# A change to a kernel

A Trainium2 kernel in raw Bass. Each change is traced through the code before it is run; then its result is given, and at the end why.

## The inputs

From the reference program:

~~~python
kernel_name = 'mk_flamingo_gated_d1_seqx_r4_b26ce0'
~~~

The reference program's inputs, by name, type and shape:

~~~text
x: float32 [32, 256, 256]
ctx_512: float32 [32, 77, 128]
g_xattn: float32 [1]
g_ffn: float32 [1]
L0_xattn_Wq: float32 [256, 256]
L0_xattn_bq: float32 [256]
L0_xattn_Wk: float32 [128, 256]
L0_xattn_bk: float32 [256]
L0_xattn_Wv: float32 [128, 256]
L0_xattn_bv: float32 [256]
L0_xattn_Wo: float32 [256, 256]
L0_xattn_bo: float32 [256]
L0_ffn_router: float32 [256, 8]
L0_ffn_experts_gate: float32 [8, 256, 128]
L0_ffn_experts_up: float32 [8, 256, 128]
L0_ffn_experts_down: float32 [8, 128, 256]
L0_ffn_shared_gate: float32 [256, 256]
L0_ffn_shared_up: float32 [256, 256]
L0_ffn_shared_down: float32 [256, 256]
~~~

## The kernel

This version passes the check below. Parts that the changes do not touch are left out, as marked.

~~~python
from contextlib import ExitStack
import concourse.bass as bass
from concourse import mybir
F32 = mybir.dt.float32
F32R = mybir.dt.float32r
U32 = mybir.dt.uint32
ALU = mybir.AluOpType
ACT = mybir.ActivationFunctionType
AX = mybir.AxisListType
P = 128
B, S, D = 32, 256, 256
LK, DC = 77, 128
HEADS, DK = 16, 16
NG, HPG = 4, 4
GW = HPG * LK
LE = LK + LK % 2
NB = -(-GW // P)
REST = GW - (NB - 1) * P
TPB = S // P
KD = D // P
E, DE, DS = 8, 128, 256
NCH = DS // P + E
NSH = DS // P
FW = NCH * P
PAIR = 2 * S
TPP = PAIR // P
NPAIR = B * S // PAIR
EPS = 1e-5
PEEL = 5
N_SMALL = 10
SCALE = DK ** -0.5
class Step:
    def __init__(self, k, off):
        self.k, self.off = k, off
    @property
    def index(self):
        return self.k * 2 + self.off
    @property
    def parity(self):
        return self.off % 2
    def plus(self, n):
        return Step(self.k, self.off + n)
    def count(self, per, n):
        return self.k * (2 * per) + (per * self.off + n)
def reach(eng, sem, step, per, n):
    if isinstance(step.k, int):
        if step.count(per, n) > 0:
            eng.wait_ge(sem, step.count(per, n))
    else:
        assert per * step.off + n > 0, "a register may hold zero"
        eng.wait_ge(sem, step.count(per, n))
def landed(eng, sems, step, n=1):
    value = step.k * (16 * n) + (step.off // 2 + 1) * (16 * n)
    if isinstance(step.k, int):
        if value > 0:
            eng.wait_ge(sems[step.parity], value)
    else:
        assert step.off // 2 + 1 > 0, "a register may hold zero"
        eng.wait_ge(sems[step.parity], value)
def f32(ap):
    return ap.bitcast(F32)
def build(nc, x, ctx_in, g_xattn, g_ffn, Wq, bq, Wk, bk, Wv, bv, Wo, bo, router,
          e_gate, e_up, e_down, s_gate, s_up, s_down, ident_in, mask_in, iota_in, out):
    with ExitStack() as ctx:
        def sb(name, shape, dt=F32):
            return ctx.enter_context(nc.sbuf_tensor(name, shape, dt))
        def sem(name):
            return ctx.enter_context(nc.semaphore(name))
# ... lines 69 to 97 left out
        xT = sb("xT", [P, 2, KD, S], F32R)
        cT = sb("cT", [P, 2, 2, NB * P], F32R)
        qf = sb("qf", [P, KD, S])
        qst = sb("qst", [P, NG, S], F32R)
        kt = sb("kt", [P, NG, LK])
        kt2 = sb("kt2", [P, 2, NG, LK], F32R)
        kbd = sb("kbd", [P, 2, NG, LK, HPG], F32R)
        vm = sb("vm", [P, NB * NG, HPG, DK])
        vbd = sb("vbd", [P, NB * NG, 2, HPG * DK], F32R)
        pr = sb("pr", [P, 2, TPB, NG, GW])
        mx = sb("mx", [P, 2, HEADS // 2])
        den = sb("den", [P, TPB, HEADS])
        rden = sb("rden", [P, TPB, HEADS])
        pT = sb("pT", [P, 2, NB * NG, S], F32R)
        otmp = sb("otmp", [64, KD, 2 * S])
        of = sb("of", [P, KD, S])
# ... lines 114 to 117 left out
        def over_pr(*dims):
            n = 1
            for d in dims:
                n *= d
            taken[0] += n
            flat = pr[:].rearrange("p a t g n -> p (a t g n)")[:, taken[0] - n:taken[0]]
            names = "abc"[:len(dims)]
            return flat.rearrange(f"p ({' '.join(names)}) -> p {' '.join(names)}", **dict(zip(names, dims))) \
                if len(dims) > 1 else flat
        x1p = over_pr(2, TPP, D)
        xh2 = over_pr(TPP, D)
# ... lines 129 to 131 left out
        top = over_pr(TPP, 8)
        topi = over_pr(TPP, 8).bitcast(U32)
        topf = over_pr(TPP, 8)
        ex = over_pr(TPP, E)
        hot = over_pr(2, TPP, E)
        esum = over_pr(TPP)
        einv = over_pr(TPP)
        coef = over_pr(2, TPP, E)
        h2 = pT[:].rearrange("p a b c -> p (a b c)")[:, 0:4 * PAIR].rearrange("p (a b c) -> p a b c", a=2, b=2)
        psS = ctx.enter_context(nc.psum_tensor("psS", [P, 4, 512], F32))
        psT = ctx.enter_context(nc.psum_tensor("psT", [P, 2, 512], F32))
        psM = ctx.enter_context(nc.psum_tensor("psM", [P, 2, 512], F32))
        x1_dram = nc.dram_tensor("x1_scratch", (B * S, D), F32, kind="Internal").ap()
        (w_in, w_hi, w_lo, w_zero, w_gain, w_bias, w_bvwo) = map(sem, (
            "w_in", "w_hi", "w_lo", "w_zero", "w_gain", "w_bias", "w_bvwo"))
        w_stage = [sem("w_stage0"), sem("w_stage1")]
        a_x = [sem("a_in0"), sem("a_in1")]
        a_res = [sem("a_res0"), sem("a_res1")]
        a_st = [sem("a_st0"), sem("a_st1")]
        (a_stat, a_mv, a_eps, a_rstd, a_xh, a_xTp, a_xThi, a_xTlo, a_cTp, a_cThi, a_cTlo, a_q, a_qf, a_qhi,
         a_qlo, a_k, a_kt, a_kthi, a_ktlo, a_kbhi, a_kblo, a_s, a_mx, a_sub, a_exp, a_den, a_rden, a_pn,
         a_pTp, a_pThi, a_pTlo, a_o, a_otmp, a_of, a_ohi, a_olo, a_v, a_vm, a_vhi, a_vlo, a_wo,
         a_xb, a_x1) = [sem("a_" + n) for n in (
            "stat mv eps rstd xh xTp xThi xTlo cTp cThi cTlo q qf qhi qlo k kt kthi ktlo kbhi kblo s mx "
            "sub exp den rden pn pTp pThi pTlo o otmp of ohi olo v vm vhi vlo wo xb x1").split()]
# ... lines 157 to 165 left out
        rows = lambda w: w.rearrange("(k p) n -> p k n", p=P)
        one = lambda t, i: t[:, i].rearrange("p a b -> p (a b)") if len(t.shape) == 4 else t[:, i]
        jobs = [([(rows(Wq), 0, (KD, D))], lambda i: one(wq, i), KD * D),
                ([(Wk.rearrange("p (g n) -> p g n", g=NG), 64 * r, (NG, P, 64)) for r in range(2)],
                 lambda i: one(wk, i), NG * P),
                ([(Wv, 0, None)], lambda i: wv[:, i], D),
                ([(rows(Wo), 0, (KD, D))], lambda i: one(wo, i), KD * D),
                ([(rows(router), 0, (KD, E))], lambda i: wr[:, i, :, 0:E], KD * E)]
        for w_s, w_e, target in ((s_gate, e_gate, wg), (s_up, e_up, wu)):
            for k in range(KD):
                jobs.append(([(w_s[k * P:(k + 1) * P, :], 0, None),
                              (w_e[:, k * P:(k + 1) * P, :].rearrange("e p d -> p e d"), DS, (E, DE))],
                             lambda i, k=k, target=target: target[:, i, k, :], FW))
        for h in range(2):
            n0, n1 = (0, 5) if h == 0 else (5, NCH)
            parts = ([(rows(s_down), 0, (NSH, D))] if h == 0 else [])
            m0 = NSH if h == 0 else n0
            parts.append((e_down[m0 - NSH:n1 - NSH].rearrange("e p d -> p e d"), (m0 - n0) * D, (n1 - m0, D)))
            jobs.append((parts, lambda i, n0=n0, n1=n1: wd[:, i, n0:n1, :].rearrange("p a b -> p (a b)"),
                         (n1 - n0) * D))
        def staged(n):
            parts, target, width = jobs[n]
            v = stage[n % 2][:, 0:width]
            return v.rearrange("p (a b) -> p a b", a=KD) if n == 4 else v
        job_parts = [sum(len(j[0]) for j in jobs[n % 2:n + 1:2]) for n in range(len(jobs))]
        @block.sync
        def _(sp):
            def load_x(b):
                reach(sp, a_xh, b, 1, -1)
                reach(sp, a_cTp, b, 1, -1)
                sp.dma_start(xin[:, b.parity], x[b.index].rearrange("(t p) d -> p t d", p=P)
                             ).then_inc(a_x[b.parity], 16)
                sp.dma_start(cin[:, b.parity], ctx_in[b.index]).then_inc(a_x[b.parity], 16)
            def load_res(b):
                reach(sp, a_xb, b, 1, -1)
                sp.dma_start(xres[:, b.parity], x[b.index].rearrange("(t p) d -> p t d", p=P)
                             ).then_inc(a_res[b.parity], 16)
            def store_x1(b):
                reach(sp, a_x1, b, 1, 1)
                sp.dma_start(x1_dram[bass.ds(b.index * S, S), :].rearrange("(t p) d -> p t d", p=P),
                             x1b[:, b.parity]).then_inc(a_st[b.parity], 16)
            def load_x1(p):
                landed(sp, b_st, p.plus(-2))
                sp.dma_start(x1p[:, p.parity],
                             x1_dram[bass.ds(p.index * PAIR, PAIR), :].rearrange("(t p) d -> p t d", p=P)
                             ).then_inc(b_x[p.parity], 16)
            def store_out(p):
                reach(sp, b_acc, p, NCH - NSH + 1, NCH - NSH + 1)
                sp.dma_start(out[bass.ds(p.index * PAIR, PAIR), :].rearrange("(t p) d -> p t d", p=P),
                             x1p[:, p.parity]).then_inc(b_st[p.parity], 16)
# ... lines 216 to 226 left out
            for n, (parts, target, width) in enumerate(jobs):
                if n >= 2:
                    sp.wait_ge(w_lo, n - 1)
                for src, at, dims in parts:
# ... lines 231 to 233 left out
                    elif len(dims) == 2:
                        dst = dst[:, at:at + dims[0] * dims[1]].rearrange("p (a b) -> p a b", a=dims[0])
                    else:
                        dst = dst[:, 0:dims[0] * dims[1]].rearrange("p (a b) -> p a b", a=dims[0])[
                            :, :, at:at + dims[2]]
                    sp.dma_start(dst, src).then_inc(w_stage[n % 2], 16)
            load_x(Step(0, 1))
            def iteration(i):
                last = isinstance(i.k, int)
                if not last or i.off + 2 < B:
                    load_x(i.plus(2))
                if not last or 1 <= i.off <= B:
                    load_res(i.plus(-1))
                if not last or i.off >= 2:
                    store_x1(i.plus(-2))
            for i in range(PEEL):
# ... lines 250 to 260 left out
            with sp.Fori(0, (NPAIR - 2) // 2) as k:
                for off in (1, 2):
                    load_x1(Step(k, off + 1))
                    store_out(Step(k, off))
            store_out(Step(0, NPAIR - 1))
            landed(sp, b_st, Step(0, NPAIR - 2))
            landed(sp, b_st, Step(0, NPAIR - 1))
        @block.tensor
        def _(pe):
            mm = nc.tensor.matmul
            def scores(i, steps):
                for s in steps:
                    t, hh = s // 2, s % 2
                    if s == 0:
                        reach(pe, a_qhi, i, 1, 1)
                        reach(pe, a_qlo, i, 2, 2)
                        reach(pe, a_kbhi, i, 1, 1)
                        reach(pe, a_kblo, i, 1, 1)
                    reach(pe, a_sub, i, 4, s - 1)
                    for g2 in range(2):
                        g = 2 * hh + g2
                        for part in range(2):
                            last = mm(psS[:, 2 * (s % 2) + g2, 0:GW], qst[:, g, t * P:(t + 1) * P],
                                      kbd[:, part, g].rearrange("p k j -> p (k j)"),
                                      start=(part == 0), stop=(part == 1))
                    last.then_inc(a_s, 1)
            def out_proj(i):
                reach(pe, a_ohi, i, 1, 1)
                reach(pe, a_olo, i, 1, 1)
                reach(pe, a_pTlo, i, 6, 6)
                for t in range(TPB):
                    n = 0
                    for m in range(KD):
                        for a, w in ((0, 0), (0, 1), (1, 0)):
                            last = mm(psT[:, 1, t * D:(t + 1) * D], oT[:, a, m, t * P:(t + 1) * P],
                                      wo[:, w, m, :], start=(n == 0), stop=(n == 5))
                            n += 1
                last.then_inc(a_wo, 1)
            def turn_x(b):
                reach(pe, a_xh, b, 1, 1)
                reach(pe, a_otmp, b, 1, -2)
                reach(pe, a_of, b, 1, -2)
                for k in range(KD):
                    for t in range(TPB):
                        last = nc.tensor.transpose(psM[:, 0, k * S + t * P:k * S + (t + 1) * P],
                                                   xh[:, t, k * P:(k + 1) * P], ident[:])
                last.then_inc(a_xTp, 1)
                landed(pe, a_x, b, 2)
                nc.tensor.transpose(psM[:, 1, 0:LK], cin[:, b.parity], ident[0:LK, 0:LK]).then_inc(a_cTp, 1)
            def queries(b):
                reach(pe, a_xThi, b, 1, 1)
                reach(pe, a_xTlo, b, 1, 1)
                for m in range(KD):
                    n = 0
                    for k in range(KD):
                        for w, a in ((0, 0), (1, 0), (0, 1)):
                            last = mm(psM[:, 0, m * S:(m + 1) * S], wq[:, w, k, m * P:(m + 1) * P],
                                      xT[:, a, k, :], start=(n == 0), stop=(n == 5))
                            n += 1
                last.then_inc(a_q, 1)
            def keys(b):
                reach(pe, a_cThi, b, 1, 1)
                reach(pe, a_cTlo, b, 1, 1)
                for g in range(NG):
                    for n, (w, a) in enumerate(((0, 0), (1, 0), (0, 1))):
                        last = mm(psM[:, 1, g * LE:(g + 1) * LE], wk[:, w, g, :], cT[:, b.parity, a, 0:LE * HPG:HPG],
                                  start=(n == 0), stop=(n == 2))
                last.then_inc(a_k, 1)
            def values(b):
                reach(pe, a_cThi, b, 1, 1)
                reach(pe, a_cTlo, b, 1, 1)
                reach(pe, a_pTlo, b.plus(-1), 6, 6)
                for blk in range(NB):
                    for n, (a, w) in enumerate(((0, 0), (0, 1), (1, 0))):
                        last = mm(psT[:, blk // 2, (blk % 2) * D:(blk % 2 + 1) * D],
                                  cT[:, b.parity, a, blk * P:(blk + 1) * P], wv[:, w, :], start=(n == 0), stop=(n == 2))
                last.then_inc(a_v, 1)
            def turn_p(b, steps):
                for s in steps:
                    t, blk = s // NB, s % NB
                    rows_of = P if blk < NB - 1 else REST
                    if blk == 0:
                        reach(pe, a_pn, b, 2, t + 1)
                    if s == 0:
                        reach(pe, a_vm, b, 1, 1)
                    if s == 1:
                        reach(pe, a_x1, b, 1, 0)
                    if s >= 2 and blk < NB - 1:
                        reach(pe, a_pTlo, b, 6, s - 1)
                    for g in range(NG):
                        if blk == NB - 2 and g == NG - 1:
                            reach(pe, a_pTlo, b, 6, s)
                        last = nc.tensor.transpose(psT[0:rows_of, s % 2, g * P:(g + 1) * P],
                                                   pr[:, b.parity, t, g, blk * P:blk * P + rows_of], ident[:])
                    last.then_inc(a_pTp, 1)
            def attend(b):
                reach(pe, a_pThi, b, 6, 6)
                reach(pe, a_pTlo, b, 6, 6)
                reach(pe, a_vhi, b, 1, 1)
                reach(pe, a_vlo, b, 1, 1)
                for g in range(NG):
                    n = 0
                    for blk in range(NB):
                        for part in range(2):
                            last = mm(psM[:, g // 2, (g % 2) * S:(g % 2 + 1) * S],
                                      vbd[:, blk * NG + g].rearrange("p a b -> p (a b)"),
                                      pT[:, part, blk * NG + g, :], start=(n == 0), stop=(n == 2 * NB - 1))
                            n += 1
                last.then_inc(a_o, 1)
            def iteration(i):
                inner = not isinstance(i.k, int)
                now, nxt = inner or i.off < B, inner or i.off + 1 < B
                past, out_of = inner or 1 <= i.off <= B, inner or i.off >= 2
                if now:
                    scores(i, (0, 1))
                if nxt:
                    turn_x(i.plus(1))
                if out_of:
                    out_proj(i.plus(-2))
                if past:
                    turn_p(i.plus(-1), (0, 1))
                if now:
                    scores(i, (2,))
                if nxt:
                    queries(i.plus(1))
                if past:
                    turn_p(i.plus(-1), (2,))
                if now:
                    scores(i, (3,))
                if nxt:
                    keys(i.plus(1))
                if past:
                    turn_p(i.plus(-1), (3, 4, 5))
                    read = i.plus(1) if nxt else Step(0, B - 1)
                    reach(pe, a_qf, read, 1, 1)
                    reach(pe, a_kt, read, 1, 1)
                    attend(i.plus(-1))
                if now:
                    values(i)
            pe.wait_ge(w_lo, 2)
            pe.wait_ge(w_hi, 2)
            pe.wait_ge(w_in, 16 * N_SMALL)
            pe.wait_ge(w_lo, len(jobs))
            pe.wait_ge(w_bias, 2)
            n = 0
            for m in range(KD):
                for a, w in ((0, 0), (0, 1), (1, 0)):
                    last = mm(psT[:, 0, 0:D], bv_b[:, a, m, :], wo[:, w, m, :], start=(n == 0), stop=(n == 5))
                    n += 1
            last.then_inc(w_bvwo, 1)
# ... lines 411 to 420 left out
            def transposes(p):
                reach(pe, b_xh, p, 1, 1)
                reach(pe, b_lg, p, 1, 0)
                for k in range(KD):
                    for t in range(TPP):
                        last = nc.tensor.transpose(psM[:, k, t * P:(t + 1) * P],
                                                   xh2[:, t, k * P:(k + 1) * P], ident[:])
                    last.then_inc(b_xTp, 1)
            def route(p):
                reach(pe, b_xThi, p, 2, 2)
                reach(pe, b_xTlo, p, 2, 2)
                n = 0
                for k in range(KD):
                    for w, a in ((0, 0), (1, 0), (0, 1)):
                        last = mm(psM[:, 0, :], wr[:, w, k, :], x2T[:, p.parity, a, k, :],
                                  start=(n == 0), stop=(n == 5))
                        n += 1
                last.then_inc(b_lgp, 1)
            def route_back(p):
                if isinstance(p.k, int):
                    reach(pe, b_lgT, p, 1, 1)
                for t in range(TPP):
                    last = nc.tensor.transpose(psM[:, 1, t * E:(t + 1) * E], lgT[:, t * P:(t + 1) * P],
                                               ident[0:E, 0:E])
                last.then_inc(b_lgt, 1)
            def gate_up(p, m):
                c = m % 2
                reach(pe, b_h, p, NCH, m - 1)
                for w2, base, done in ((wg, 0, b_g), (wu, 1, b_u)):
                    n = 0
                    for k in range(KD):
                        for w, a in ((0, 0), (1, 0), (0, 1)):
                            last = mm(psS[:, 2 * c + base, :], w2[:, w, k, m * P:(m + 1) * P],
                                      x2T[:, p.parity, a, k, :], start=(n == 0), stop=(n == 5))
                            n += 1
                    last.then_inc(done, 1)
            def down(p, m, ahead=False):
# ... lines 458 to 474 left out
                last.then_inc(b_y, 1)
            def pair(p, prep, nxt):
                for m in range(NCH):
                    if m + 1 < NCH:
# ... lines 479 to 498 left out
        def _(act):
# ... lines 500 to 506 left out
            def front_x(b):
                reach(act, a_xTp, b, 1, 1)
                reach(act, a_q, b, 1, 0)
                nc.scalar.copy(xT[:, 0].rearrange("p a b -> p (a b)"), psM[:, 0, :]).then_inc(a_xThi, 1)
                reach(act, a_cTp, b, 1, 1)
                reach(act, a_v, b, 1, -1)
                nc.scalar.copy(cT[:, b.parity, 0, 0:GW].rearrange("p (k j) -> p k j", j=HPG),
                               psM[:, 1, 0:LK].unsqueeze(2).broadcast_to([P, LK, HPG])).then_inc(a_cThi, 1)
            def front_q(b):
                reach(act, a_q, b, 1, 1)
                reach(act, a_qlo, b, 2, 0)
                for m in range(KD):
                    last = nc.scalar.activation(qf[:, m, :], psM[:, 0, m * S:(m + 1) * S], ACT.Identity,
                                                bias=bq_c[:, m:m + 1])
                last.then_inc(a_qf, 1)
            def front_qhi(b):
                reach(act, a_s, b, 4, 0)
                reach(act, a_qf, b, 1, 1)
                for r in range(2):
                    rs = slice(64 * r, 64 * r + 64)
                    last = nc.scalar.copy(qst[rs, r::2, :], qf[rs, :, :])
                last.then_inc(a_qhi, 1)
            def front_k(b):
                reach(act, a_kt, b, 1, 1)
                reach(act, a_kbhi, b, 1, 0)
                nc.scalar.copy(kt2[:, 0], kt[:]).then_inc(a_kthi, 1)
            def front_kb(b):
                reach(act, a_ktlo, b, 1, 1)
                reach(act, a_s, b, 4, 0)
                for j in range(HPG):
                    last = nc.scalar.activation(kbd[:, 1, :, :, j], f32(kt2[:, 1]), ACT.Copy,
                                                scale=mask[:, 0, j:j + 1])
                last.then_inc(a_kblo, 1)
            def exps(i, s):
                t, hh = s // 2, s % 2
                reach(act, a_sub, i, 4, s + 1)
                v = pr[:, i.parity, t, 2 * hh:2 * hh + 2, :]
                nc.scalar.activation(v, v, ACT.Exp, scale=SCALE).then_inc(a_exp, 1)
            def turned(b, steps):
                for s in steps:
                    t, blk = s // NB, s % NB
                    rs = slice(0, P if blk < NB - 1 else REST)
                    reach(act, a_pTp, b, 6, s + 1)
                    if s == 0:
                        reach(act, a_o, b, 1, 0)
                    nc.scalar.copy(pT[rs, 0, NG * blk:NG * (blk + 1), t * P:(t + 1) * P],
                                   psT[rs, s % 2, :].rearrange("p (g n) -> p g n", g=NG)).then_inc(a_pThi, 1)
            def attended(b):
                reach(act, a_o, b, 1, 1)
                reach(act, a_of, b, 1, 0)
                nc.scalar.copy(otmp[:], psM[64:P, :, :]).then_inc(a_otmp, 1)
            def attend_hi(b):
                reach(act, a_of, b, 1, 1)
                reach(act, a_wo, b, 1, 0)
                nc.scalar.copy(oT[:, 0], of[:]).then_inc(a_ohi, 1)
            def values(b):
                reach(act, a_vm, b, 1, 1)
                reach(act, a_o, b, 1, 0)
                nc.scalar.copy(vbd[:, :, 0, :], vm[:].rearrange("p a j d -> p a (j d)")).then_inc(a_vhi, 1)
            def iteration(i):
                inner = not isinstance(i.k, int)
                now, nxt, past = inner or i.off < B, inner or i.off + 1 < B, inner or 1 <= i.off <= B
                if now:
                    exps(i, 0)
                    exps(i, 1)
                if nxt:
                    front_x(i.plus(1))
                if past:
                    turned(i.plus(-1), (0, 1))
                if now:
                    exps(i, 2)
                if nxt:
                    front_q(i.plus(1))
                if past:
                    turned(i.plus(-1), (2,))
                if now:
                    exps(i, 3)
                if nxt:
                    front_k(i.plus(1))
                if past:
                    turned(i.plus(-1), (3,))
                if nxt:
                    front_qhi(i.plus(1))
                    front_kb(i.plus(1))
                if past:
                    turned(i.plus(-1), (4, 5))
                    attended(i.plus(-1))
                if now:
                    values(i)
                if past:
                    attend_hi(i.plus(-1))
            act.wait_ge(w_zero, 5)
            front_x(Step(0, 0))
            front_q(Step(0, 0))
            front_k(Step(0, 0))
            front_qhi(Step(0, 0))
            front_kb(Step(0, 0))
            for i in range(PEEL):
                iteration(Step(0, i))
            with act.Fori(0, (B - 3 - PEEL) // 2) as k:
                iteration(Step(k, PEEL))
                iteration(Step(k, PEEL + 1))
            for i in range(B - 3, B + 2):
                iteration(Step(0, i))
            def hi(p):
                for k in range(KD):
                    reach(act, b_xTp, p, 2, k + 1)
                    nc.scalar.copy(x2T[:, p.parity, 0, k, :], psM[:, k, :]).then_inc(b_xThi, 1)
            def logits(p):
                reach(act, b_lgp, p, 1, 1)
                reach(act, b_lgt, p, 1, 0)
                nc.scalar.copy(lgT[:], psM[0:E, 0, :]).then_inc(b_lgT, 1)
            def exp(p):
                reach(act, b_sub, p, 1, 1)
                nc.scalar.activation(ex[:], ex[:], ACT.Exp).then_inc(b_exp, 1)
            def chunk(p, m):
                reach(act, b_g, p, NCH, m + 1)
                reach(act, b_h, p, NCH, m - 1)
                nc.scalar.activation(sil[m % 2], psS[:, 2 * (m % 2), :], ACT.Silu).then_inc(b_sil, 1)
                reach(act, b_h, p, NCH, m + 1)
                reach(act, b_y, p, NCH, m - 1)
                nc.scalar.copy(h2[:, m % 2, 0, :], hf[:, m % 2, :]).then_inc(b_hhi, 1)
            def pair(p, prep):
                for m in range(NCH):
                    chunk(p, m)
                    if prep and m == 4:
                        hi(p.plus(1))
                    if prep and m == 5:
                        logits(p.plus(1))
                    if prep and m == 7:
                        exp(p.plus(1))
            hi(Step(0, 0))
# ... lines 639 to 646 left out
        def _(dve):
            V = nc.vector
# ... lines 649 to 658 left out
            def stats_of(b, src, done):
                for t in range(TPB):
                    V.bn_stats(stats[:, t, :], src[:, t, :]).then_inc(a_stat, 1)
                reach(dve, a_stat, b, TPB, TPB)
                V.memset(gate[:, 0:1], 0.0)
                for t in range(TPB):
                    last = V.bn_aggr(mv[:, t, :], stats[:, t, :])
                last.then_inc(done, 1)
            def norm_stats(b):
                landed(dve, a_x, b, 2)
                stats_of(b, xin[:, b.parity], a_mv)
            def norm(b):
                reach(dve, a_rstd, b, 1, 1)
                reach(dve, a_mv, b, 1, 1)
                reach(dve, a_xTp, b, 1, 0)
                for t in range(TPB):
                    last = V.tensor_scalar(xh[:, t, :], xin[:, b.parity, t, :], mv[:, t, 0:1], rstd[:, t:t + 1],
                                           ALU.subtract, ALU.mult)
                last.then_inc(a_xh, 1)
            def split_weights():
                for n, (parts, target, width) in enumerate(jobs):
                    dve.wait_ge(w_hi, n + 1)
                    V.tensor_tensor(target(1), staged(n), f32(target(0)), ALU.subtract
                                    ).then_inc(w_lo, 1)
                dve.wait_ge(w_lo, len(jobs))
            def shift(i, s):
                t, hh = s // 2, s % 2
                reach(dve, a_s, i, 4, s + 1)
                bank = psS[:, 2 * (s % 2):2 * (s % 2) + 2, 0:GW]
                reach(dve, a_sub, i, 4, s - 1)
                V.tensor_reduce(mx[:, s % 2, :], bank.rearrange("p g (k j) -> p g j k", j=HPG), AX.X, ALU.max
                                ).then_inc(a_mx, 1)
                reach(dve, a_mx, i, 4, s + 1)
                if s == 0:
                    reach(dve, a_pTp, i, 6, -6)
                V.tensor_tensor(
                    pr[:, i.parity, t, 2 * hh:2 * hh + 2, :].rearrange("p g (k j) -> p g k j", j=HPG),
                    bank.rearrange("p g (k j) -> p g k j", j=HPG),
                    mx[:, s % 2, :].rearrange("p (g j) -> p g j", g=2).unsqueeze(2).broadcast_to([P, 2, LK, HPG]),
                    ALU.subtract).then_inc(a_sub, 1)
            def sums(i, t):
                reach(dve, a_exp, i, 4, 2 * t + 2)
                reach(dve, a_rden, i, 2, t - 1)
                V.tensor_reduce(den[:, t, :], pr[:, i.parity, t].rearrange("p g (k j) -> p g j k", j=HPG),
                                AX.X, ALU.add).then_inc(a_den, 1)
                reach(dve, a_den, i, 2, t + 1)
                reach(dve, a_pn, i, 2, t - 1)
                V.reciprocal(rden[:, t, :], den[:, t, :]).then_inc(a_rden, 1)
            def residual(i):
                reach(dve, a_wo, i, 1, 1)
                reach(dve, a_xb, i, 1, 1)
                landed(dve, a_st, i.plus(-2))
                V.scalar_tensor_tensor(x1b[:, i.parity].rearrange("p a b -> p (a b)"), psT[:, 1, :],
                                       gains[:, 2:3], xbias[:].rearrange("p a b -> p (a b)"),
                                       ALU.mult, ALU.add).then_inc(a_x1, 1)
            def front(b):
                reach(dve, a_xThi, b, 1, 1)
                V.tensor_tensor(xT[:, 1].rearrange("p a b -> p (a b)"), psM[:, 0, :],
                                f32(xT[:, 0]).rearrange("p a b -> p (a b)"), ALU.subtract).then_inc(a_xTlo, 1)
                reach(dve, a_cThi, b, 1, 1)
                V.tensor_tensor(cT[:, b.parity, 1, 0:GW].rearrange("p (k j) -> p k j", j=HPG),
                                psM[:, 1, 0:LK].unsqueeze(2).broadcast_to([P, LK, HPG]),
                                f32(cT[:, b.parity, 0, 0:GW]).rearrange("p (k j) -> p k j", j=HPG), ALU.subtract
                                ).then_inc(a_cTlo, 1)
            def front_k(b):
                reach(dve, a_k, b, 1, 1)
                reach(dve, a_kthi, b, 1, 0)
                reach(dve, a_ktlo, b, 1, 0)
                V.tensor_tensor(kt[:], psM[:, 1, 0:NG * LE].rearrange("p (g k) -> p g k", g=NG)[:, :, 0:LK],
                                bk_c[:].unsqueeze(2).broadcast_to([P, NG, LK]), ALU.add).then_inc(a_kt, 1)
                reach(dve, a_kthi, b, 1, 1)
                reach(dve, a_kt, b, 1, 1)
                reach(dve, a_kblo, b, 1, 0)
                V.tensor_tensor(kt2[:, 1], kt[:], f32(kt2[:, 0]), ALU.subtract).then_inc(a_ktlo, 1)
            def turned(b, steps):
                for s in steps:
                    t, blk = s // NB, s % NB
                    rs = slice(0, P if blk < NB - 1 else REST)
                    reach(dve, a_pThi, b, 6, s + 1)
                    V.tensor_tensor(pT[rs, 1, NG * blk:NG * (blk + 1), t * P:(t + 1) * P],
                                    psT[rs, s % 2, :].rearrange("p (g n) -> p g n", g=NG),
                                    f32(pT[rs, 0, NG * blk:NG * (blk + 1), t * P:(t + 1) * P]), ALU.subtract
                                    ).then_inc(a_pTlo, 1)
            def attended(b):
                reach(dve, a_otmp, b, 1, 1)
                reach(dve, a_ohi, b, 1, 0)
                reach(dve, a_olo, b, 1, 0)
                for r in range(2):
                    last = V.tensor_tensor(of[64 * r:64 * r + 64, :, :], psM[0:64, :, r * S:(r + 1) * S],
                                           otmp[:, :, r * S:(r + 1) * S], ALU.add)
                last.then_inc(a_of, 1)
            def values(b):
                reach(dve, a_v, b, 1, 1)
                reach(dve, a_vlo, b, 1, 0)
                V.tensor_tensor(vm[:], psT[:].rearrange("p a b -> p (a b)")[:, 0:NB * D].rearrange(
                                    "p (a j d) -> p a j d", j=HPG, d=DK),
                                mask[:, 1].unsqueeze(1).unsqueeze(3).broadcast_to([P, NB * NG, HPG, DK]), ALU.mult
                                ).then_inc(a_vm, 1)
            def iteration(i):
                inner = not isinstance(i.k, int)
                now, nxt = inner or i.off < B, inner or i.off + 1 < B
                past, out_of = inner or 1 <= i.off <= B, inner or i.off >= 2
                after = inner or i.off + 2 < B
                if now:
                    shift(i, 0)
                    shift(i, 1)
                if nxt:
                    front(i.plus(1))
                if out_of:
                    residual(i.plus(-2))
                if past:
                    turned(i.plus(-1), (0,))
                if now:
                    shift(i, 2)
                if past:
                    turned(i.plus(-1), (1,))
                if now:
                    shift(i, 3)
                if past:
                    turned(i.plus(-1), (2,))
                if nxt:
                    front_k(i.plus(1))
                if past:
                    turned(i.plus(-1), (3,))
                if now:
                    sums(i, 0)
                if past:
                    turned(i.plus(-1), (4,))
                if now:
                    sums(i, 1)
                if past:
                    turned(i.plus(-1), (5,))
                if after:
                    norm_stats(i.plus(2))
                if past:
                    attended(i.plus(-1))
                if after:
                    norm(i.plus(2))
                if now:
                    values(i)
            norm_stats(Step(0, 0))
            norm(Step(0, 0))
            split_weights()
            dve.wait_ge(w_zero, 5)
            dve.wait_ge(w_gain, 1)
            dve.wait_ge(w_bvwo, 1)
            V.tensor_tensor(bo_g[:], psT[:, 0, 0:D], bo_g[:], ALU.add).then_inc(w_bias, 1)
            dve.wait_ge(w_bias, 3)
            V.tensor_scalar(bo_g[:], bo_g[:], gains[:, 2:3], None, ALU.mult).then_inc(w_bias, 1)
            front(Step(0, 0))
            norm_stats(Step(0, 1))
            front_k(Step(0, 0))
            norm(Step(0, 1))
# ... lines 812 to 818 left out
            def stats2(p):
                landed(dve, b_x, p)
                for t in range(TPP):
                    V.bn_stats(stats[:, t, :], x1p[:, p.parity, t, :]).then_inc(b_stat, 1)
                reach(dve, b_stat, p, TPP, TPP)
                V.memset(gate[:, 1:2], 0.0)
                for t in range(TPP):
                    last = V.bn_aggr(mv[:, t, :], stats[:, t, :])
                last.then_inc(b_mv, 1)
            def norm2(p):
                reach(dve, b_rstd, p, 1, 1)
                reach(dve, b_mv, p, 1, 1)
                reach(dve, b_xTp, p, 2, 0)
                for t in range(TPP):
                    last = V.tensor_scalar(xh2[:, t, :], x1p[:, p.parity, t, :], mv[:, t, 0:1], rstd[:, t:t + 1],
                                           ALU.subtract, ALU.mult)
                last.then_inc(b_xh, 1)
            def lo(p):
                for k in range(KD):
                    reach(dve, b_xThi, p, 2, k + 1)
                    V.tensor_tensor(x2T[:, p.parity, 1, k, :], psM[:, k, :], f32(x2T[:, p.parity, 0, k, :]),
                                    ALU.subtract).then_inc(b_xTlo, 1)
            def top2(p):
                reach(dve, b_lgt, p, 1, 1)
                V.tensor_copy(lg[:], psM[:, 1, 0:TPP * E].rearrange("p (t e) -> p t e", t=TPP)).then_inc(b_lg, 1)
                reach(dve, b_lg, p, 1, 1)
                V.memset(gate[:, 2:3], 0.0)
# ... lines 846 to 862 left out
            def coefs(p):
# ... lines 864 to 875 left out
                reach(dve, b_cf, p, 2, 1)
                V.tensor_scalar(coef[:, p.parity], ex[:], gains[:, 3:4], None, ALU.mult).then_inc(b_cf, 1)
            def hidden(p, m):
                c = m % 2
                reach(dve, b_sil, p, NCH, m + 1)
                reach(dve, b_u, p, NCH, m + 1)
                reach(dve, b_hlo, p, NCH, m - 1)
                V.tensor_tensor(hf[:, c, :], psS[:, 2 * c + 1, :], sil[c], ALU.mult).then_inc(b_h, 1)
                reach(dve, b_hhi, p, NCH, m + 1)
                V.tensor_tensor(h2[:, c, 1, :], hf[:, c, :], f32(h2[:, c, 0, :]), ALU.subtract
                                ).then_inc(b_hlo, 1)
            def add_up(p, m):
# ... lines 888 to 901 left out
                last.then_inc(b_acc, 1)
            def pair(p, prep, nxt):
                for m in range(NCH):
                    if m + 1 < NCH:
                        hidden(p, m + 1)
                    elif nxt:
                        hidden(p.plus(1), 0)
                    add_up(p, m)
                    if prep and m == 1:
                        stats2(p.plus(1))
                    if prep and m == 2:
                        norm2(p.plus(1))
                    if prep and m == 3:
                        lo(p.plus(1))
                    if prep and m == 5:
                        top2(p.plus(1))
                    if prep and m == 7:
                        coefs(p.plus(1))
            stats2(Step(0, 0))
# ... lines 921 to 931 left out
        def _(pool):
            G = nc.gpsimd
            def inv_std(step, n, mv_done, eps_done, rstd_done):
                reach(pool, mv_done, step, 1, 1)
                G.tensor_tensor(rstd[:, 0:n], mv[:, 0:n, 1], eps[:, 0:n], ALU.add).then_inc(eps_done, 1)
                reach(pool, eps_done, step, 1, 1)
                G.tensor_tensor(rstd[:, 0:n], rstd[:, 0:n], half_neg[:, 0:n], ALU.pow).then_inc(rstd_done, 1)
            def normalise(i, t):
                reach(pool, a_rden, i, 2, t + 1)
                for g2 in range(0, NG, 2):
                    v = pr[:, i.parity, t, g2:g2 + 2].rearrange("p g (k j) -> p g k j", j=HPG)
                    last = G.tensor_tensor(v, v, rden[:, t, HPG * g2:HPG * (g2 + 2)].rearrange("p (g j) -> p g j", g=2
                                           ).unsqueeze(2).broadcast_to([P, 2, LK, HPG]), ALU.mult)
                last.then_inc(a_pn, 1)
            def bias(b):
                landed(pool, a_res, b)
                reach(pool, a_x1, b, 1, 0)
                G.tensor_tensor(xbias[:], xres[:, b.parity], bo_g[:].unsqueeze(1).broadcast_to([P, TPB, D]),
                                ALU.add).then_inc(a_xb, 1)
            def front(b):
                reach(pool, a_qhi, b, 1, 1)
                reach(pool, a_s, b, 4, 0)
                reach(pool, a_pn, b, 2, -1)
                for r in range(2):
                    rs, ro = slice(64 * r, 64 * r + 64), slice(64 * (1 - r), 64 * (1 - r) + 64)
                    G.tensor_tensor(qst[ro, r::2, :], qf[rs, :, :], f32(qst[rs, r::2, :]), ALU.subtract
                                    ).then_inc(a_qlo, 1)
                    reach(pool, a_qlo, b, 2, r + 1)
                reach(pool, a_kthi, b, 1, 1)
                G.tensor_tensor(kbd[:, 0].rearrange("p g k j -> p (g k) j"),
                                f32(kt2[:, 0]).rearrange("p g k -> p (g k)").unsqueeze(2).broadcast_to([P, NG * LK, HPG]),
                                mask[:, 0].unsqueeze(1).broadcast_to([P, NG * LK, HPG]), ALU.mult
                                ).then_inc(a_kbhi, 1)
            def attend(b):
                reach(pool, a_ohi, b, 1, 1)
                G.tensor_tensor(oT[:, 1], of[:], f32(oT[:, 0]), ALU.subtract).then_inc(a_olo, 1)
            def values(b):
                reach(pool, a_vhi, b, 1, 1)
                G.tensor_tensor(vbd[:, :, 1, :], vm[:].rearrange("p a j d -> p a (j d)"), f32(vbd[:, :, 0, :]),
                                ALU.subtract).then_inc(a_vlo, 1)
            def iteration(i):
                inner = not isinstance(i.k, int)
                now, nxt = inner or i.off < B, inner or i.off + 1 < B
                past, out_of = inner or 1 <= i.off <= B, inner or i.off >= 2
                if out_of:
                    bias(i.plus(-2))
                if now:
                    normalise(i, 0)
                if nxt:
                    front(i.plus(1))
                if inner or i.off + 2 < B:
                    inv_std(i.plus(2), TPB, a_mv, a_eps, a_rstd)
                if now:
                    normalise(i, 1)
                if past:
                    attend(i.plus(-1))
                if now:
                    values(i)
            pool.wait_ge(w_zero, 3)
            inv_std(Step(0, 0), TPB, a_mv, a_eps, a_rstd)
            front(Step(0, 0))
            inv_std(Step(0, 1), TPB, a_mv, a_eps, a_rstd)
            pool.wait_ge(w_bias, 4)
            for i in range(PEEL):
                iteration(Step(0, i))
            with pool.Fori(0, (B - 3 - PEEL) // 2) as k:
                iteration(Step(k, PEEL))
                iteration(Step(k, PEEL + 1))
            for i in range(B - 3, B + 2):
                iteration(Step(0, i))
            inv_std(Step(0, 0), TPP, b_mv, b_eps, b_rstd)
            inv_std(Step(0, 1), TPP, b_mv, b_eps, b_rstd)
            with pool.Fori(0, (NPAIR - 2) // 2) as k:
                inv_std(Step(k, 2), TPP, b_mv, b_eps, b_rstd)
                inv_std(Step(k, 3), TPP, b_mv, b_eps, b_rstd)
_INS = ['x', 'ctx_512', 'g_xattn', 'g_ffn', 'L0_xattn_Wq', 'L0_xattn_bq', 'L0_xattn_Wk', 'L0_xattn_bk',
# ... lines 1008 to 1010 left out
def kernel(**inputs):
# ... lines 1012 to 1016 left out
    arrays["ident"] = np.eye(P, dtype=np.float32)
    row = np.arange(P)[:, None]
    arrays["head_masks"] = np.stack([row % (HPG * DK) // DK == np.arange(HPG), row % HPG == np.arange(HPG)],
                                    1).astype(np.float32)
    arrays["expert_numbers"] = np.tile(np.arange(E, dtype=np.float32), (P, 1))
    args = [nc.dram_tensor("in_" + n, a.shape, mybir.dt.from_np(a.dtype), kind="ExternalInput").ap()
            for n, a in arrays.items()]
    out = nc.dram_tensor("out", (B * S, D), F32, kind="ExternalOutput").ap()
# ... lines 1025 to 1028 left out
~~~

## The check

Each version is built for the chip and then run in the instruction-level simulator with its race detector on. The run must end, and the outputs must be finite and agree with the reference within bounds. A version can fail by a data race, a semaphore race, a deadlock, NaN or inf, wrong values, a read of memory that it has not written, or a refusal by the build. The simulator fills memory that was never written with NaN and refuses most reads of bytes that still belong to an earlier tile.

## Change 1, to the kernel above

~~~diff
--- before.py
+++ after.py
@@ -141,6 +141,7 @@
         psS = ctx.enter_context(nc.psum_tensor("psS", [P, 4, 512], F32))
         psT = ctx.enter_context(nc.psum_tensor("psT", [P, 2, 512], F32))
         psM = ctx.enter_context(nc.psum_tensor("psM", [P, 2, 512], F32))
+        turn_bank = [psT[:, 0], psT[:, 1], psT[:, 0], psM[:, 0], psM[:, 1], psT[:, 1]]
         x1_dram = nc.dram_tensor("x1_scratch", (B * S, D), F32, kind="Internal").ap()
         (w_in, w_hi, w_lo, w_zero, w_gain, w_bias, w_bvwo) = map(sem, (
             "w_in", "w_hi", "w_lo", "w_zero", "w_gain", "w_bias", "w_bvwo"))
@@ -287,7 +288,10 @@
             def out_proj(i):
                 reach(pe, a_ohi, i, 1, 1)
                 reach(pe, a_olo, i, 1, 1)
-                reach(pe, a_pTlo, i, 6, 6)
+                if isinstance(i.k, int) and 2 * i.k + i.off == B - 1:
+                    reach(pe, a_pTlo, i, 6, 6)
+                else:
+                    reach(pe, a_pTlo, i.plus(1), 6, 2)
                 for t in range(TPB):
                     n = 0
                     for m in range(KD):
@@ -335,22 +339,25 @@
                         last = mm(psT[:, blk // 2, (blk % 2) * D:(blk % 2 + 1) * D],
                                   cT[:, b.parity, a, blk * P:(blk + 1) * P], wv[:, w, :], start=(n == 0), stop=(n == 2))
                 last.then_inc(a_v, 1)
-            def turn_p(b, steps):
+            def turn_p(b, steps, read=None):
                 for s in steps:
                     t, blk = s // NB, s % NB
                     rows_of = P if blk < NB - 1 else REST
                     if blk == 0:
                         reach(pe, a_pn, b, 2, t + 1)
-                    if s == 0:
+                    if s < 2:
                         reach(pe, a_vm, b, 1, 1)
-                    if s == 1:
-                        reach(pe, a_x1, b, 1, 0)
-                    if s >= 2 and blk < NB - 1:
-                        reach(pe, a_pTlo, b, 6, s - 1)
+                    if s == 3:
+                        reach(pe, a_qf, read, 1, 1)
+                    if s == 4:
+                        reach(pe, a_kt, read, 1, 1)
                     for g in range(NG):
                         if blk == NB - 2 and g == NG - 1:
-                            reach(pe, a_pTlo, b, 6, s)
-                        last = nc.tensor.transpose(psT[0:rows_of, s % 2, g * P:(g + 1) * P],
+                            if s == 1:
+                                reach(pe, a_pTlo, b, 6, 1)
+                            else:
+                                reach(pe, a_x1, b, 1, 0)
+                        last = nc.tensor.transpose(turn_bank[s][0:rows_of, g * P:(g + 1) * P],
                                                    pr[:, b.parity, t, g, blk * P:blk * P + rows_of], ident[:])
                     last.then_inc(a_pTp, 1)
             def attend(b):
@@ -375,8 +382,6 @@
                     scores(i, (0, 1))
                 if nxt:
                     turn_x(i.plus(1))
-                if out_of:
-                    out_proj(i.plus(-2))
                 if past:
                     turn_p(i.plus(-1), (0, 1))
                 if now:
@@ -387,13 +392,12 @@
                     turn_p(i.plus(-1), (2,))
                 if now:
                     scores(i, (3,))
+                if out_of:
+                    out_proj(i.plus(-2))
                 if nxt:
                     keys(i.plus(1))
                 if past:
-                    turn_p(i.plus(-1), (3, 4, 5))
-                    read = i.plus(1) if nxt else Step(0, B - 1)
-                    reach(pe, a_qf, read, 1, 1)
-                    reach(pe, a_kt, read, 1, 1)
+                    turn_p(i.plus(-1), (3, 4, 5), i.plus(1) if nxt else Step(0, B - 1))
                     attend(i.plus(-1))
                 if now:
                     values(i)
@@ -550,7 +554,7 @@
                     if s == 0:
                         reach(act, a_o, b, 1, 0)
                     nc.scalar.copy(pT[rs, 0, NG * blk:NG * (blk + 1), t * P:(t + 1) * P],
-                                   psT[rs, s % 2, :].rearrange("p (g n) -> p g n", g=NG)).then_inc(a_pThi, 1)
+                                   turn_bank[s][rs].rearrange("p (g n) -> p g n", g=NG)).then_inc(a_pThi, 1)
             def attended(b):
                 reach(act, a_o, b, 1, 1)
                 reach(act, a_of, b, 1, 0)
@@ -565,10 +569,15 @@
                 nc.scalar.copy(vbd[:, :, 0, :], vm[:].rearrange("p a j d -> p a (j d)")).then_inc(a_vhi, 1)
             def iteration(i):
                 inner = not isinstance(i.k, int)
-                now, nxt, past = inner or i.off < B, inner or i.off + 1 < B, inner or 1 <= i.off <= B
+                now, nxt = inner or i.off < B, inner or i.off + 1 < B
+                past, out_of = inner or 1 <= i.off <= B, inner or i.off >= 2
                 if now:
                     exps(i, 0)
                     exps(i, 1)
+                if out_of:
+                    attend_hi(i.plus(-2))
+                if past:
+                    values(i.plus(-1))
                 if nxt:
                     front_x(i.plus(1))
                 if past:
@@ -582,19 +591,14 @@
                 if now:
                     exps(i, 3)
                 if nxt:
+                    front_qhi(i.plus(1))
                     front_k(i.plus(1))
                 if past:
-                    turned(i.plus(-1), (3,))
+                    turned(i.plus(-1), (3, 4, 5))
                 if nxt:
-                    front_qhi(i.plus(1))
                     front_kb(i.plus(1))
                 if past:
-                    turned(i.plus(-1), (4, 5))
                     attended(i.plus(-1))
-                if now:
-                    values(i)
-                if past:
-                    attend_hi(i.plus(-1))
             act.wait_ge(w_zero, 5)
             front_x(Step(0, 0))
             front_q(Step(0, 0))
@@ -736,7 +740,7 @@
                     rs = slice(0, P if blk < NB - 1 else REST)
                     reach(dve, a_pThi, b, 6, s + 1)
                     V.tensor_tensor(pT[rs, 1, NG * blk:NG * (blk + 1), t * P:(t + 1) * P],
-                                    psT[rs, s % 2, :].rearrange("p (g n) -> p g n", g=NG),
+                                    turn_bank[s][rs].rearrange("p (g n) -> p g n", g=NG),
                                     f32(pT[rs, 0, NG * blk:NG * (blk + 1), t * P:(t + 1) * P]), ALU.subtract
                                     ).then_inc(a_pTlo, 1)
             def attended(b):
@@ -764,32 +768,25 @@
                     shift(i, 1)
                 if nxt:
                     front(i.plus(1))
+                if past:
+                    turned(i.plus(-1), (0, 1))
+                if now:
+                    shift(i, 2)
+                if past:
+                    turned(i.plus(-1), (2,))
+                if now:
+                    shift(i, 3)
+                if after:
+                    norm_stats(i.plus(2))
                 if out_of:
                     residual(i.plus(-2))
-                if past:
-                    turned(i.plus(-1), (0,))
-                if now:
-                    shift(i, 2)
-                if past:
-                    turned(i.plus(-1), (1,))
-                if now:
-                    shift(i, 3)
-                if past:
-                    turned(i.plus(-1), (2,))
                 if nxt:
                     front_k(i.plus(1))
                 if past:
-                    turned(i.plus(-1), (3,))
+                    turned(i.plus(-1), (3, 4, 5))
                 if now:
                     sums(i, 0)
-                if past:
-                    turned(i.plus(-1), (4,))
-                if now:
                     sums(i, 1)
-                if past:
-                    turned(i.plus(-1), (5,))
-                if after:
-                    norm_stats(i.plus(2))
                 if past:
                     attended(i.plus(-1))
                 if after:
@@ -951,7 +948,8 @@
             def front(b):
                 reach(pool, a_qhi, b, 1, 1)
                 reach(pool, a_s, b, 4, 0)
-                reach(pool, a_pn, b, 2, -1)
+                reach(pool, a_vlo, b, 1, -1)
+                reach(pool, a_pn, b, 2, -2)
                 for r in range(2):
                     rs, ro = slice(64 * r, 64 * r + 64), slice(64 * (1 - r), 64 * (1 - r) + 64)
                     G.tensor_tensor(qst[ro, r::2, :], qf[rs, :, :], f32(qst[rs, r::2, :]), ALU.subtract
@@ -974,19 +972,17 @@
                 now, nxt = inner or i.off < B, inner or i.off + 1 < B
                 past, out_of = inner or 1 <= i.off <= B, inner or i.off >= 2
                 if out_of:
+                    attend(i.plus(-2))
                     bias(i.plus(-2))
-                if now:
-                    normalise(i, 0)
+                if past:
+                    values(i.plus(-1))
                 if nxt:
                     front(i.plus(1))
                 if inner or i.off + 2 < B:
                     inv_std(i.plus(2), TPB, a_mv, a_eps, a_rstd)
                 if now:
+                    normalise(i, 0)
                     normalise(i, 1)
-                if past:
-                    attend(i.plus(-1))
-                if now:
-                    values(i)
             pool.wait_ge(w_zero, 3)
             inv_std(Step(0, 0), TPB, a_mv, a_eps, a_rstd)
             front(Step(0, 0))
~~~

### Trace

1. The hunks in order.
   - `turn_bank` maps turn steps 0..5 to psT0, psT1, psT0, psM0, psM1, psT1.
   - `out_proj` (writes psT1) waits on `a_pTlo` of batch i+1 at 2, or on 6 of its own batch when that batch is B-1.
   - `turn_p` has new waits: `a_vm` at s=1 too, `a_qf` at s=3, `a_kt` at s=4 and `a_x1` before g=3 of s=4; `a_pTlo` 1 before g=3 of s=1 stays. The waits `a_pTlo` s-1, and s at s=4, go.
   - PE iteration: `out_proj` moves after `scores(3)`.
   - ACT: `turned` reads `turn_bank`; `attend_hi` and `values` move one iteration later; `front_qhi` precedes `front_k`.
   - DVE: `turned`, `residual`, `norm_stats` and `sums` are regrouped.
   - Pool: `front` waits on `a_vlo` -1 and `a_pn` -2; `attend` and `values` move one iteration later; `normalise(0)` moves after `front`.

2. The turn writes, at iteration i with b=i-1. NB=3, so blk=s%3 and `blk == NB - 2` holds at s=1 and s=4.
   s=0 writes psT0, and s=1 writes psT1. Their last user is `values(b)` (PE writes, DVE `vm` reads), covered by `reach(pe, a_vm, b, 1, 1)`. Before that, psT1 held `out_proj(b-2)` output, read by `residual(b-2)`.

3. Does `values(i)` on PE, at the end of iteration i, overwrite psT1 before its readers finish? s=5 writes psT1 in the same iteration, and `values` waits `a_pTlo, b.plus(-1), 6, 6`, so all six turns of i-1 are read. That turn at s=5 itself follows `a_x1` before g=3 of s=4, with `reach(pe, a_x1, b, 1, 0)`, count b, meaning residuals 0..b-1=i-2. So `out_proj(i-2)` output is consumed before s=5. This closes.

4. s=2 writes psT0 after s=0. Is s=0 read by then? The wait `reach(pe, a_pTlo, b, 6, 1)` sits before g=3 of s=1, earlier in PE order, so `a_pTlo` >= 6b+1. DVE's subtract for s=0 waits on `a_pThi` s+1, so ACT's read is also done. Closed.

5. s=3 writes psM0. Writers and readers of psM0 this iteration: `turn_x(i+1)`, read by `front_x` and DVE `front`; `queries(i+1)`, which waits `a_xThi`/`a_xTlo`; then `front_q` reads it, signalled by `a_qf`. `reach(pe, a_qf, read, 1, 1)` covers that. For the tail, `read` is Step(0,31), already met; `attend(i-2)` output in psM0 must then be covered otherwise. At i=31 there is no `turn_x`, and psM0 still holds `attend(29)`, read by ACT `otmp` and DVE `of`. Normally `turn_x(b)` waits `a_otmp` and `a_of` with n=-2, i.e. batches through b-3... count b-2 means batches 0..b-3; with b=i+1 that is 0..i-2, right for `attend(i-2)`.
   At i=31, turn_p(30) s=3 has `a_qf` and `a_pn` only. What covers `attend(29)`, done on PE in iteration 30? `out_proj(29)` precedes it on PE and waits `a_ohi` 30, which comes from `attend_hi(29)`, which waits `a_of` 30, whose add waits `a_otmp`. So both reads are done. At i=32, `out_proj(30)` covers `attend(30)` likewise.

6. s=4 writes psM1. Last user is `keys(i+1)`, read by `front_k` on DVE giving `a_kt`; `reach(pe, a_kt, read, 1, 1)` covers it. Also `turn_x` writes cin's transpose in psM1, consumed before `keys` through `a_cThi`/`a_cTlo`. In the tail `out_proj` covers it, as in step 5.
   `attend(b)` then writes psM0 and psM1 after `a_pTlo` 6b+6, so steps 3 and 4 are read. Partition rows of s=5 are REST=308-256=52, unchanged.

7. `out_proj(i-2)` writes psT1 after `scores(3)` and waits `i.plus(1)` at 2, i.e. `a_pTlo` >= 6(i-1)+2: turn s=1 of b=i-1 is read. Next user of psT1 is s=5. Good. The exception: `2 * i.k + i.off == B - 1`, with i.k=0 in peeled steps, is batch 31 at i=33; no turn of 32 exists, and it waits on 6 of batch 31. In the loop i.k is a register, so the else branch is taken. Batch 30 at i=32 uses turns of 31, which exist. At i=2, `out_proj(0)` waits for 6*1+2=8. Fine.
   It also reads `oT`: hi by ACT, lo by Pool.

8. Does `oT` stay safe? ACT `attend_hi(b)` waits `a_wo, b, 1, 0` (out_proj(b-1) done). Pool `attend` writes `oT[:,1]` after `a_ohi` b+1, which follows that. `attended` on DVE rewrites `of` after `a_ohi` b and `a_olo` b. `attended(b)` on DVE at iteration i=b+1 needs `a_ohi`,`a_olo` of b-1=i-2, produced on ACT and Pool at the start of iteration i. No cycle.

9. ACT's new order in iteration i: exps 0,1; `attend_hi(i-2)`; `values(i-1)`; `front_x(i+1)`; turned(0,1); exps 2; `front_q`; turned(2); exps 3; `front_qhi`; `front_k`; turned(3,4,5); `front_kb`; `attended`.
   `attend_hi(i-2)` needs `a_of` i-1, from DVE's end of iteration i-1, and `a_wo` i-2, from `out_proj(i-3)` in PE iteration i-1. `values(i-1)` needs `a_vm` i, from DVE's end of i-1, and `a_o` i-1, meaning attend(i-2). All earlier. `turned` s=0 waits `a_o` b, attend(i-2): met.

10. `front_x(i+1)` waits `a_v, b, 1, -1`: count i, values(0..i-1), which is PE's previous iteration. `cT` parity is the reuse of i-1, whose `values` has finished. Good.
    `front_qhi(i+1)` waits `a_s` 4(i+1), scores(3) of i, and `a_qf`. It is now before turned(3); PE's `scores(3)` precedes `out_proj`, so no circle. `front_kb` waits `a_ktlo` of i+1 and comes after turned(3,4,5).

11. DVE order: shifts 0,1; front; turned(0,1); shift 2; turned 2; shift 3; `norm_stats(i+2)`; `residual(i-2)`; `front_k`; turned(3,4,5); sums; `attended`; `norm`; values.
    Shift 2 waits `a_s` 4i+3; PE does `scores(2)` after turn_p(0,1), which needs DVE turned(0) for its g=3. Fine. `scores(2)` waits `a_sub` 4i+1, shift 0. `scores(3)` waits shift 1.
    `front_k(i+1)` waits `a_k`: PE `keys` follows `out_proj(i-2)`, which needs `a_pTlo` 2 (done before), `a_ohi`, `a_olo`. PE at s=4 g=3 waits on `a_x1` for i-2, and `residual(i-2)` precedes turned(3) on DVE.

12. `front_k` on DVE internally waits `a_kthi, b, 1, 1`: ACT `front_k` comes after `front_qhi`, which waits only on `a_s` and `a_qf`. Also `a_kblo, b, 1, 0`: ACT `front_kb(i)`, earlier. Is there a cycle through turned(2)? ACT does it before; PE turns s=2 before scores(3). No.
    ACT `front_k` waits `a_kbhi, b, 1, 0`: Pool `front(i)`, one iteration back.

13. Residual needs `a_xb` i-1: Pool `bias(i-2)`, at the start of Pool iteration i after `attend(i-2)`, which needs `a_ohi`. `bias` waits `a_x1, b, 1, 0`, residual(i-3), DVE iteration i-1. `xres` was loaded at SP iteration i-1 as `load_res(i-2)`, with `a_xb` of count i-3. Fine.

14. Pool front: order is attend(i-2), bias, values(i-1), front(i+1), inv_std(i+2), normalise(i,0), normalise(i,1). `front(i+1)` waits `a_vlo, b, 1, -1`: count i, batches 0..i-1, signalled by `values(i-1)` just before. `a_pn, b, 2, -2`: 2i, normalise through i-1. Both met. The builder's assertion needs per*off+n>0 in the loop: off>=6, so positive.
    `inv_std(i+2)` waits `a_mv` i+3, from DVE `norm_stats(i+2)`. `norm_stats` precedes `residual`, `front_k` and sums on DVE. It needs `stats_of`: x loaded, which SP does in iteration i after `a_xh` i+1, `a_cTp` i+1 - both earlier.
    `normalise(i,0)` needs `a_rden` from `sums(i,0)`; DVE's sums wait on `exps` 0..3, done by ACT before. `sums(i,1)` waits `a_pn`, `2i+0`, for t=1 n=0: normalise of i-1. `sums` t=0 waits -1. Neither needs normalise(i,0). `a_rden` t-1 is own.

15. Does `norm_stats(i+2)` moved earlier overwrite `mv` or `stats` still in use? `mv` for i+1 is read by `norm(i+1)` on DVE in iteration i-1, and by Pool `inv_std(i+1)`, whose `a_rstd` `norm` waited on. In stats_of the writer of `mv` follows `norm`'s reads in DVE queue order and behind `reach(dve, a_stat, b, TPB, TPB)`; `norm(i+1)` and `norm_stats(i+2)` are separated by `values(i-1)` and the shifts with waits, farther apart than before. The VectorE page describes a flush after every operation with a start gap between operations, and the danger it measures is read-after-write; this is a write-after-read, and the `a_stat` wait covers it. Pool's `rstd` write for i+2 waits on `a_mv`, later in DVE order than `norm(i+1)`.

16. Does `pr` stay ordered? `shift(i,0)` waits `a_pTp` 6(i-1): turns of batch i-2, the same parity, done. `normalise(i)` writes `pr`; PE's s=0 waits `a_pn` 2(i-1)+1 and s=3 waits 2(i-1)+2, counting Pool iteration i-1.

17. Do `vm`, `vbd` stay ordered? DVE `values(i)` rewrites `vm` after `a_vlo` i, Pool's values(i-1), which itself waits `a_vhi`. `vbd` hi by ACT `values(i-1)` waits `a_o` i-1, so `attend(i-2)` has read. Pool's `vbd` lo rides on `a_vhi`. PE `attend(i-1)` waits for `a_vhi`, `a_vlo` i. In the last trips: i=32 runs `values(31)` on ACT and Pool because past covers off<=B; i=33 runs `attend_hi(31)` and Pool `attend(31)`. All 32 batches are served.

18. Cross-engine semaphore ordering: removed PE waits `a_pn, -1` on Pool became -2 only because Pool itself does normalise later. `qst`: Pool front writes `qst[ro]` after `a_qhi` and `a_s` 4(i+1), so scores(i) are done. `qf`: ACT `front_q` waits `a_qlo` 2b. `kbd[:,0]` also under `a_s`.

19. A bank shared by engines: do any two touch one bank at once?
    At psM0 s=3, ACT reads after `a_pTp` s+1, DVE after `a_pThi`. At psM1 s=4, ACT `turned` 4 may read psM1 while DVE reads psM0: different banks. s=5 in psT1 while DVE reads s=4 in psM1 likewise. PE's s=1 in psT1 and s=2 in psT0: DVE may still read s=1 in psT1 while PE writes s=2 in psT0, distinct.
    s=5's psT1 after residual, which is a DVE read: closed in step 3. `values` writing psT0/psT1 waits on all six.

20. One more collision: `out_proj(i-2)` writes psT1 while `residual(i-3)` might read it? `a_x1` for i-3: the previous iteration's s=4 waited `a_x1` i-1... at iteration i-1, b=i-2, count i-2, residuals 0..i-3. Met. In iteration 33 there is no turn; out_proj(31) must follow residual(30). At i=32, turn_p(31) s=4 waits `a_x1` 31, residuals 0..30, so closed. At i=33 `a_pTlo` 6 for batch 31 also covers s=5.

21. Phase two follows: route and gate code use psM and psS, and the MoE preamble sits in left-out lines (479 to 498). `attend(31)` in psM is covered by `out_proj(31)` through `a_ohi` at i=33. `x1p` lies over `pr`, whose last turn is batch 31 at i=32, unchanged. `h2` over `pT` follows `attend(31)`, likewise.

22. Peel check: i=0 has `nxt`, `now` and `after` only; Pool `front(1)` waits `a_vlo` 1-1=0 and `a_pn` 0, skipped. PE turn s=0 waits `a_vm` 1. At i=1 `a_x1` count 0 is skipped. All advance. In-loop: `i.plus(1)` in out_proj gives off>=5, positive counts.

23. Weighed: every retargeted bank has a wait for its last reader, and the reordered queues have no circle. The riskiest access is the s=3 transpose into psM0 in the tail, where the `a_qf` wait is stale; `reach(pe, a_ohi, i, 1, 1)` in the moved `out_proj` closes it, and s=5 into psT1 is closed by `a_x1`. The forecast is that the version passes.

Verdict before the run: it passes the check (chance of passing: 84 in 100).

### Result

The version passed the check.

## Why change 1 passed

A near version deadlocked:

~~~text
DeadlockException: Deadlock detected!
simulate(): machine quiescent with 53 timeline(s) still parked — deadlock:
  core 0 I-1818: parked on SemWait { wait: SyncWait { sync_type: semaphore, id: 145, ant_name: Some("a_pTlo"), wait_mode: sem_ge_imm, wait_value: Some(194), wait_reg: None }, receive_overhead_ns: 29 }
  core 0 I-1836: parked on DeviceA
~~~

From that version to this one:

~~~diff
--- before.py
+++ after.py
@@ -289,5 +289,8 @@
                 reach(pe, a_ohi, i, 1, 1)
                 reach(pe, a_olo, i, 1, 1)
-                reach(pe, a_pTlo, i.plus(1), 6, 2)
+                if isinstance(i.k, int) and 2 * i.k + i.off == B - 1:
+                    reach(pe, a_pTlo, i, 6, 6)
+                else:
+                    reach(pe, a_pTlo, i.plus(1), 6, 2)
                 for t in range(TPB):
                     n = 0
~~~

The tail of `out_proj` is where this change could most easily break. It now runs before `turn_p(3, 4, 5)` and writes psT1, so it need only wait until the next batch's s=1 turn, which uses psT1, has been read: `reach(pe, a_pTlo, i.plus(1), 6, 2)`. For batch 31 there is no next batch. DVE increments `a_pTlo` once per turn step, 32 × 6 = 192 in all, while that line asks for 6 × 32 + 2 = 194.

The near version asks this for every batch, and its message shows I-1818 parked on `a_pTlo` with `wait_value: Some(194)`. The line that differs, `if isinstance(i.k, int) and 2 * i.k + i.off == B - 1:`, sends batch 31 to 6 × 31 + 6 = 192, which is reached and also covers the s=5 read of psT1.

The last batch that takes the other branch, batch 30, asks 6 × 31 + 2 = 188, which turns 0 and 1 of batch 31 supply before `out_proj` in the same iteration. The rule comes from the code and the message: a wait must not exceed the increments the program makes.

On a chip. No chip run of this version is shown, and a pass in the simulator leaves that open.

The trace in hindsight. The forecast was right. Step 7 decided it: it found that no turn of batch 32 exists and that batch 31 takes the own-batch wait.

Step 15 is false in "farther apart than before": `norm_stats` moved from after `sums` to after `shift(i, 3)`, so it is nearer to `norm(i+1)`. Between them `front(i+1)` still waits on `a_xThi`, which follows `a_xTp` and so `a_xh`.

Step 18 is false in "removed PE waits `a_pn`, -1": that wait stands in Pool's `front`.

Step 22 is false in "giving off>=5": loop offsets 5 and 6 give `i.plus(-2).plus(1)` offsets 4 and 5, least count 6 × 4 + 2 = 26, still positive. PE's own loop is left out.

Step 21 rested partly on left-out lines; the pass settles it for the simulator.

To carry over. When a wait is retargeted from an iteration's own batch to the next one, compare its value in the last iteration with the total increments the program makes, and check that the exceptional branch still covers the last reader of the bank.
